# A change to a kernel

A Trainium2 kernel in raw Bass. Each change is traced through the code before it is run; then its result is given, and at the end why.

## The inputs

From the reference program:

~~~python
kernel_name = 'mk_prb_d2_jaxref_r8_d4d57d'
~~~

The reference program's inputs, by name, type and shape:

~~~text
L0_attn_X: float32 [8, 256, 128]
L0_attn_ln_g: float32 [128]
L0_attn_ln_b: float32 [128]
L0_attn_W_up1: float32 [256, 128]
L0_attn_conv_w: float32 [256, 1, 4]
L0_attn_conv_b: float32 [256]
L0_attn_W_ll: float32 [288, 256]
L0_attn_b_ll: float32 [288]
L0_attn_A_log: float32 [256, 16]
L0_attn_W_up2: float32 [256, 128]
L0_attn_W_down: float32 [128, 256]
L0_attn_b_down: float32 [128]
L0_ffn_Wr: float32 [128, 8]
L0_ffn_W1: float32 [8, 128, 512]
L0_ffn_b1: float32 [8, 512]
L0_ffn_W2: float32 [8, 512, 128]
L0_ffn_b2: float32 [8, 128]
L1_attn_Wq: float32 [8, 16, 16]
L1_attn_Wk: float32 [8, 16, 16]
L1_attn_Wv: float32 [8, 16, 16]
L1_attn_W1: float32 [128, 128]
L1_attn_W2: float32 [128, 128]
L1_attn_gn_w: float32 [128]
L1_attn_gn_b: float32 [128]
L1_ffn_Wr: float32 [128, 16]
L1_ffn_br: float32 [16]
L1_ffn_W1: float32 [16, 128, 512]
L1_ffn_b1: float32 [16, 512]
L1_ffn_W2: float32 [16, 512, 128]
L1_ffn_b2: float32 [16, 128]
~~~

## The kernel

This version passes the check below. Parts that the changes do not touch are left out, as marked.

~~~python
from contextlib import ExitStack
import concourse.bass as bass
from concourse import mybir
F32 = mybir.dt.float32
BF16 = mybir.dt.bfloat16
I32 = mybir.dt.int32
U32 = mybir.dt.uint32
ALU = mybir.AluOpType
ACT = mybir.ActivationFunctionType
AX = mybir.AxisListType
P = 128
NB, L = 8, 256
T = NB * L
NT = T // P
CH = 512
NC = T // CH
DI, N, K = 256, 16, 4
NH2 = DI // P
LP = L + K
HID = 512
HC = HID // P
E0, KTOP = 8, (T * 2) // 8
E1 = 16
SLOTT = 48
SLOTS = SLOTT * P
YLAG = 6
LAG = 3
HEADS, HD = 8, 16
SC = 384
EPS = 1e-5
ROW1 = P + 2
ROW = P + E0
PB = HID + P
ROUNDS = 16
class Chain:
    def __init__(self, eng, sem):
        self.eng, self.sem, self.n, self.calls = eng, sem, 0, 0
    def __call__(self, ins):
        ins.then_inc(self.sem, 1)
        self.n = self.n + 1
        self.calls += 1
        self.eng.wait_ge(self.sem, self.n)
    def more(self, ins):
        ins.then_inc(self.sem, 1)
        self.n = self.n + 1
        self.calls += 1
    def loop(self, i, per):
        self.start, self.per, self.calls = self.n, per, 0
        self.n = self.start + i * per
    def end(self, count):
        assert self.calls == self.per, self.calls
        self.n = self.start + count * self.per
def layer_pair(nc, x, cf, mask_d, bits_i, bits_f, cols, conv_t, w_up1, w_up2, w_ll, a_log, a_log_t, w_down,
               wr0, w1_0, w2_0, b2_0, wq, wk, wv, wg, wo, wr1, br1, w1_1, w2_1, b_1, out):
    ctx = ExitStack()
    with ctx:
        def sb(name, shape, dt=F32):
            return ctx.enter_context(nc.sbuf_tensor(name, shape, dt))
        def sem(name):
            return ctx.enter_context(nc.semaphore(name))
        bank = [ctx.enter_context(nc.psum_tensor(f"bank{i}", [P, 512], F32)) for i in range(8)]
# ... lines 62 to 101 left out
        NCOL = cols.shape[1]
# ... lines 103 to 150 left out
        rows = nc.dram_tensor("token_rows", [T, ROW], F32, kind="Internal").ap()
        moe = nc.dram_tensor("expert_sums", [T, P], F32, kind="Internal").ap()
# ... lines 153 to 183 left out
        xd = nc.dram_tensor("slots_in", [SLOTS, ROW1], F32, kind="Internal").ap()
# ... lines 185 to 204 left out
        S = {n: sem(n) for n in names}
        block = ctx.enter_context(nc.Block())
        def expert_steps(stages):
            for s in range(E0 + 3):
                for lag, f in stages:
                    if 0 <= s - lag < E0:
                        f(s - lag)
        Z2_BANK = (4, 5, 6, 1)
        def slot_steps(eng, stages):
            def step(t, u):
                for lag, f in stages:
                    k = t - lag
                    if not isinstance(k, int) or 0 <= k < SLOTT:
                        f(k, (u - lag) % 8)
            for t in range(8):
# ... lines 220 to 225 left out
        def later(k, n):
            return not isinstance(k, int) or k >= n
        dve_at = {}
        @block.vector
        def _(dve):
            link = Chain(dve, S["dve_link"])
            V = nc.vector
            def bc(ap, n):
                return ap[:, :, None].broadcast_to([P, NT, n])
            def norm_stats(source, nth, q):
                for t in range(4 * q, 4 * q + 4):
                    link.more(V.bn_stats(bn[:, t, 0:6], source[:, t, :]))
                dve.wait_ge(S["dve_link"], link.n)
                for t in range(4 * q, 4 * q + 4):
                    link.more(V.bn_aggr(bn[:, t, 6:8], bn[:, t, 0:6]))
                dve.wait_ge(S["dve_link"], link.n)
                link(V.tensor_scalar(bn[:, 4 * q:4 * q + 4, 8], bn[:, 4 * q:4 * q + 4, 7], EPS, None, ALU.add))
                dve_at[nth, q] = link.n
            def normalize(dst, source, nth, q):
                dve.wait_ge(S["norm_root"], 4 * nth + q + 1)
                link(V.reciprocal(bn[:, 4 * q:4 * q + 4, 10], bn[:, 4 * q:4 * q + 4, 9]))
                for t in range(4 * q, 4 * q + 4):
                    link.more(V.tensor_scalar(dst[:, t, :], source[:, t, :], bn[:, t, 6:7], bn[:, t, 10:11],
                                              ALU.subtract, ALU.mult))
                dve.wait_ge(S["dve_link"], link.n)
                dve.sem_inc(S["norm_ready"], 1)
            def normalize_by(q):
                dve.wait_ge(S["norm_root"], 4 + q + 1)
                t = slice(4 * q, 4 * q + 4)
                link(V.reciprocal(bn[:, t, 10], bn[:, t, 9]))
                V.scalar_tensor_tensor(out=bn[:, t, 11], in0=bn[:, t, 6], scalar=-1.0, in1=bn[:, t, 10],
                                       op0=ALU.mult, op1=ALU.mult).then_inc(S["shift_ready"], 1)
            z2 = hbuf[:, 0, :, :].rearrange("p c (q d) -> p (c q) d", d=P)
            norms = {0: (xn, acc), 1: (z2, xn)}
            for nth, q, part in ((0, 0, 0), (0, 1, 0), (0, 0, 1), (0, 2, 0), (0, 1, 1), (0, 3, 0), (0, 2, 1), (1, 0, 0),
                                 (0, 3, 1), (1, 1, 0), (1, 0, 1), (1, 2, 0), (1, 1, 1), (1, 3, 0), (1, 2, 1), (1, 3, 1)):
                dst, source = norms[nth]
                if part and nth:
                    normalize_by(q)
                elif part:
                    normalize(dst, source, nth, q)
                else:
                    if nth == 0:
                        dve.wait_ge(S[f"ld_x{q}"], 16)
                    norm_stats(source, nth, q)
            dve.sem_inc(S["dve_done"], 2)
            def softmax_less_max(E, ready, count, ps, nth):
                s = sc[:, :, 0:E]
                dve.wait_ge(S[ready], count)
                link(V.tensor_reduce(sm[:, 0, :], ps, AX.X, ALU.max))
                link(V.tensor_tensor(s, ps, bc(sm[:, 0, :], E), ALU.subtract))
                dve_at[nth] = link.n
            def softmax_scale(E, nth):
                s = sc[:, :, 0:E]
                dve.wait_ge(S["sm_exp"], nth)
                link(V.tensor_reduce(sm[:, 1, :], s, AX.X, ALU.add))
                link(V.reciprocal(sm[:, 2, :], sm[:, 1, :]))
                link(V.tensor_tensor(s, s, bc(sm[:, 2, :], E), ALU.mult))
# ... lines 284 to 286 left out
            def per_e(ap):
                return ap[:, None, :].broadcast_to([P, NT, E0])
# ... lines 289 to 318 left out
            def part(c):
                return delta[:, c % 2, c // 2 * CH:(c // 2 + 1) * CH]
            def positive(c):
                dve.wait_ge(S["abs_r"], c + 1)
                V.tensor_scalar(part(c), bank[c % 4][:, :], colv[:, C_BD + c % 2:C_BD + c % 2 + 1], 0.0, ALU.add, ALU.max
                                ).then_inc(S["sp_free"], 1)
            def rounded(c):
                dve.wait_ge(S["exp_r"], c + 1)
                V.tensor_scalar(rests[c], exps[c], 1.0, -1.0, ALU.add, ALU.add).then_inc(S["w_less_1"], 1)
            dve.wait_ge(S["rows_x"], 16)
            dve.wait_ge(S["sum_ready"], 1)
            def running(out_, total, within):
                link(V.memset(tmp8[:, 0, 0:1, :], 0.0))
                link(V.tensor_copy(tmp8[:, 0, 1:NT, :], total[:, 0:NT - 1, :]))
                cur = 0
                for d in (1, 2, 4, 8):
                    V.tensor_copy(tmp8[:, 1 - cur, 0:d, :], tmp8[:, cur, 0:d, :]).then_inc(S["dve_link"], 1)
                    link.n += 1
                    link(V.tensor_tensor(tmp8[:, 1 - cur, d:NT, :], tmp8[:, cur, d:NT, :], tmp8[:, cur, 0:NT - d, :], ALU.add))
                    cur = 1 - cur
                link(V.tensor_tensor(out_, tmp8[:, cur, :, :], within, ALU.add))
# ... lines 340 to 389 left out
            def mult(b, s):
                n2, h = s // 2, s % 2
                dve.wait_ge(S["cbc_ready"], b * 8 + n2 + 1)
                dve.wait_ge(S["ab_free"], b * 16 + (s + 9))
                for r in range(2):
                    n = 2 * n2 + r
                    m = V.scalar_tensor_tensor(out=zb[:, s % 8, r, :], in0=zb[:, s % 8, r, :], scalar=inva[:, h, n:n + 1],
                                               in1=bank[4][:, r * L:(r + 1) * L], op0=ALU.mult, op1=ALU.mult)
                m.then_inc(S["p_ready"], 1)
            def finish(b, par):
                dve.wait_ge(S["m_evac"], b + 1)
                if later(b, 2):
                    dve.wait_ge(S["dn_ready"], b + 1)
                link(V.tensor_tensor(yg[:, par, :, :], xm[:, :, bass.ds(b * L, L)], mcur[:, par, :, :], ALU.mult))
                dve.wait_ge(S["p_free"], b * 16 + (16 + 8))
                yf = yg[:, par, :, :].rearrange("p h l -> p (h l)")
                link(V.tensor_tensor(yf, bank[5][:, :], yf, ALU.subtract))
                dve.sem_inc(S["y_free"], 1)
                V.tensor_tensor(yg[:, par, :, :], yg[:, par, :, :], gate[:, :, bass.ds(b * L, L)], ALU.mult).then_inc(S["yg_ready"], 1)
            def main(b, par):
                for s in range(16):
# ... lines 411 to 419 left out
                    elif later(b, 1):
                        mult(b - 1, 15)
                    if s == 4 and later(b, 1):
                        finish(b - 1, 1 - par)
            main(0, 0)
# ... lines 425 to 437 left out
            def one_hot(e):
                if e > 1:
                    dve.wait_ge(S["cp_ready"], e - 1)
                V.tensor_tensor(hot[:, e % 2, :, :], iota_p[:, None, :].broadcast_to([P, NT, P]),
                                place[:, :, e:e + 1].broadcast_to([P, NT, P]), ALU.is_equal).then_inc(S["hot_ready"], 1)
            def indices(e):
                dve.wait_ge(S["cp_ready"], e + 1)
                pair = bank[7][:, 0:8].rearrange("p (q c) -> p q c", c=2)
                link(V.tensor_reduce(idxf, pair, AX.X, ALU.add))
                V.tensor_copy(idx[:, 4 * e:4 * e + 4], idxf).then_inc(S["id_ready"], 1)
            def gated(e):
                dve.wait_ge(S["d_ready"], e + 1)
                if e > 1:
                    dve.wait_ge(S["added"], 64 * (e - 1))
                y = ye[:, e % 2, :, :]
                link(V.tensor_tensor(y, bank[4 + e % 2][:, :].rearrange("p (q d) -> p q d", q=4),
                                     b2b[:, e % 2, None, :].broadcast_to([P, 4, P]), ALU.add))
                V.tensor_tensor(y, y, xg[:, e % 4, :, P + e:P + e + 1].broadcast_to([P, 4, P]), ALU.mult).then_inc(S["ye_ready"], 1)
            expert_steps(((0, one_hot), (0, indices), (3, gated)))
            dve.sem_inc(S["layer0"], 1)
            def layer0_sum(q):
                dve.wait_ge(S[f"moe_in{q}"], 16)
                link(V.tensor_tensor(acc[:, 4 * q:4 * q + 4, :], acc[:, 4 * q:4 * q + 4, :], xn[:, 4 * q:4 * q + 4, :], ALU.add))
# ... lines 461 to 477 left out
            def best(half):
                for t in range(8 * half, 8 * half + 8):
                    link.more(V.max(mx8[:, t, :], sc[:, t, :]))
                dve.wait_ge(S["dve_link"], link.n)
            def best_index(half):
                for t in range(8 * half, 8 * half + 8):
                    link.more(V.max_index(ix8[:, t, :], mx8[:, t, :], sc[:, t, :]))
                dve.wait_ge(S["dve_link"], link.n)
            def chosen(w):
                link(V.tensor_copy(ixf[:, w, :], ix8[:, :, w]))
                link(V.tensor_tensor(oh[w], iota_e[:, None, :].broadcast_to([P, NT, E1]),
                                     ixf[:, w, :, None].broadcast_to([P, NT, E1]), ALU.is_equal))
            def either():
                link(V.tensor_tensor(mkb[:, :, :], oh[0], oh[1], ALU.add))
                dve.sem_inc(S["dve_done"], 1)
            def before():
                dve.wait_ge(S["pe_done"], 12)
                link(V.memset(pre[0][:, 0:1, :], 0.0))
                link(V.tensor_copy(pre[0][:, 1:NT, :], total[:, 0:NT - 1, :]))
            def double(cur, d):
                link(V.tensor_copy(pre[1 - cur][:, 0:d, :], pre[cur][:, 0:d, :]))
                link(V.tensor_tensor(pre[1 - cur][:, d:NT, :], pre[cur][:, d:NT, :], pre[cur][:, 0:NT - d, :], ALU.add))
            ti = inc8[:, 0, :]
            def tiles():
                link(V.tensor_tensor(esm[:, 0, :], pre[0][:, NT - 1, :], total[:, NT - 1, :], ALU.add))
                link(V.tensor_scalar(ti, esm[:, 0, :], float(P - 1), None, ALU.add))
                link(V.tensor_scalar(ti, ti, 7, None, ALU.logical_shift_right))
                link(V.tensor_copy(esm[:, 1, :], ti))
                link(V.memset(esm[:, 2, :], 1.0))
            def tile_sums():
                link(V.tensor_tensor_scan(esm[:, 3, :], esm[:, 2, :], esm[:, 1, :], 0.0, ALU.mult, ALU.add))
                link(V.tensor_tensor(esm[:, 4, :], esm[:, 3, :], esm[:, 1, :], ALU.subtract))
                link(V.tensor_scalar(esm[:, 4, :], esm[:, 4, :], float(P), None, ALU.mult))
            def slot_numbers():
                link(V.tensor_tensor(pre[0], pre[0], within, ALU.add))
                link(V.tensor_tensor(pre[0], pre[0], esm[:, 4, None, :].broadcast_to([P, NT, E1]), ALU.add))
            def slots(w):
                link(V.tensor_tensor(oh[w], oh[w], pre[0], ALU.mult))
                link(V.tensor_reduce(ixf[:, w, :], oh[w], AX.X, ALU.add))
                link(V.tensor_copy(slot[:, w, :], ixf[:, w, :]))
            def tile_experts():
                link(V.tensor_tensor(ek, iota_k[:, :, None].broadcast_to([P, SLOTT, E1]),
                                     esm[:, 3, None, :].broadcast_to([P, SLOTT, E1]), ALU.is_ge))
            def tile_experts2():
                link(V.tensor_reduce(ekf[:, :], ek, AX.X, ALU.add))
                link(V.tensor_scalar(eidx[:, :], ekf[:, :], float(E1 - 1), None, ALU.min))
                dve.sem_inc(S["dve_done"], 1)
            def route(b, h):
                if b == 0:
                    if h == 1:
                        softmax_scale(E1, 2)
                    if h in (3, 4):
                        best(h - 3)
                    if h in (5, 6):
                        best_index(h - 5)
                    if h == 7:
                        chosen(0)
                if b == 1:
                    if h == 0:
                        chosen(1)
                    if h == 1:
                        either()
                    if h == 5:
                        before()
                    if h == 6:
                        double(0, 1)
                    if h == 7:
                        double(1, 2)
                if b == 2:
                    if h == 0:
                        double(0, 4)
                    if h == 1:
                        double(1, 8)
                    if h == 2:
                        tiles()
                    if h == 3:
                        tile_sums()
                    if h == 4:
                        slot_numbers()
                    if h in (5, 6):
                        slots(h - 5)
                    if h == 7:
                        dve.sem_inc(S["dve_done"], 1)
                        tile_experts()
                if b == 3 and h == 0:
                    tile_experts2()
            def decay(b, h):
                dve.wait_ge(S["s_ready"], b * 8 + (h + 1))
                dve.wait_ge(S["pm_free"], b * 8 + (h + 5))
                V.tensor_tensor(pbuf[:, h % 4, :], bank[h % 4][:, 0:SC], maskd[:, h, :], ALU.mult).then_inc(S["pm_ready"], 1)
            for b in range(4):
                for h in range(HEADS):
                    decay(b, h)
                    route(b, h)
            with dve.Fori(0, NB - 4) as i:
                for h in range(HEADS):
                    decay(i + 4, h)
            dve.sem_inc(S["dve_done"], 1)
            for q in range(4):
                o = slice(q * CH, (q + 1) * CH)
                rt = hbuf[:, 1, 2 + q % 2, :]
                dve.wait_ge(S["gate_sb"], q + 1)
                link.more(V.tensor_scalar(oT[:, o], oT[:, o], colv[:, C_GB:C_GB + 1], None, ALU.add))
                dve.wait_ge(S["groot"], q + 1)
                link(V.reciprocal(rt, rt))
                link(V.tensor_tensor(rt, bank[q][:, :], rt, ALU.mult))
                V.scalar_tensor_tensor(out=oT[:, o], in0=rt, scalar=colv[:, C_GW:C_GW + 1], in1=oT[:, o],
                                       op0=ALU.mult, op1=ALU.add).then_inc(S["dve_done"], 1)
            for q in range(4):
                dve.wait_ge(S["pe_done"], 13 + q)
                t = acc[:, 4 * q:4 * q + 4, :].rearrange("p t d -> p (t d)")
                V.tensor_tensor(t, t, bank[q][:, :], ALU.add).then_inc(S["dve_done"], 1)
            def h_out(k, u):
                dve.wait_ge(S["hT_ps"], k + 1)
                if later(k, 2):
                    dve.wait_ge(S["y_ps"], k - 1)
                V.tensor_copy(hT[:, u % 2, :], bank[2 + u % 2][:, :]).then_inc(S["hT_sb"], 1)
            def y_out(k, u):
                dve.wait_ge(S["y_ps"], k + 1)
                if later(k, 4):
                    dve.wait_ge(S["added1"], k * 16 - 48)
                V.tensor_scalar(ys[:, u % 4, :], bank[6 + u % 2][:, 0:P], xs[:, u, P + 1:P + 2], None, ALU.mult).then_inc(S["y_sb"], 1)
            slot_steps(dve, ((2, h_out), (LAG, y_out)))
        @block.sync
        def _(sp):
            xv = x.rearrange("(t p) d -> p t d", p=P)
            for q in range(4):
                sp.dma_start(acc[:, 4 * q:4 * q + 4, :], xv[:, 4 * q:4 * q + 4, :]).then_inc(S[f"ld_x{q}"], 16)
            sp.dma_start(ident[:, :], cf[:, 0:P]).then_inc(S["ld_i"], 16)
            sp.dma_start(wr0s[:, :], wr0).then_inc(S["ld_r"], 16)
            for dst, src in ((bis[:, :, :, :], bits_i), (bfs[:, :, :, :], bits_f)):
                sp.dma_start(dst, src).then_inc(S["ld_s"], 16)
            for dst, src in ((colv[:, :], cols), (cfs[:, :], cf[:, P:P + 514]),
                             (abar[:, 0:4, :, :].rearrange("p a b l -> p (a b l)"), cf[:, P + 514:])):
                sp.dma_start(dst, src).then_inc(S["ld_c"], 16)
            for k in range(K):
                sp.dma_start(convb[:, k, :], conv_t[k, :].partition_broadcast(P)).then_inc(S["ld_w"], 16)
            for dst, src in ((wup1, w_up1), (wup2, w_up2),
                             (wll[:, :, :], w_ll.rearrange("(h p) e -> p h e", p=P)),
                             (wdn[:, :, :], w_down.rearrange("(h p) e -> p h e", p=P)),
                             (nega[:, :, :], a_log.rearrange("(h p) n -> p h n", p=P)),
                             (invat[:, :], a_log_t)):
                sp.dma_start(dst, src).then_inc(S["ld_w"], 16)
            def weights1(e):
                if e > 1:
                    sp.wait_ge(S["u_ready"], (e - 1) * HC)
                sp.dma_start(w1b[:, e % 2, :], w1_0[e, :, :]).then_inc(S[f"w1_in{e % 2}"], 16)
            def weights2(e):
                if e > 1:
                    sp.wait_ge(S["ye_ready"], e - 1)
                for dst, src in ((w2b[:, e % 2, :, :].rearrange("p c d -> p (c d)"), w2_0[e, :, :]),
                                 (b2b[:, e % 2, :], b2_0[e, :].partition_broadcast(P))):
                    sp.dma_start(dst, src).then_inc(S[f"w2_in{e % 2}"], 16)
            for e in range(2):
                weights1(e)
                weights2(e)
            sp.wait_ge(S["norm_ready"], 4)
            sp.dma_start(rows.rearrange("(t p) r -> p t r", p=P)[:, :, 0:P], xn[:, :, :]).then_inc(S["rows_x"], 16)
            sp.wait_ge(S["gates_ready"], 1)
            sp.dma_start(rows.rearrange("(t p) r -> p t r", p=P)[:, :, P:ROW], gts[:, :, :]).then_inc(S["rows_g"], 16)
            sp.wait_ge(S["dve_done"], 7)
            for dst, src in ((latef[:, 0:HEADS * SC + 2 * P], mask_d), (wqs, wq), (wks, wk), (wvs, wv), (wgs, wg), (wos, wo),
                             (wr1s, wr1), (br1s, br1[0, :].partition_broadcast(P))):
                sp.dma_start(dst, src).then_inc(S["ld_late"], 16)
            def resident(q):
                e = slice(4 * q, 4 * q + 4)
                sp.dma_start(w1r[:, e, :], w1_1.rearrange("e p h -> p e h")[:, e, :]).then_inc(S["ld_w1"], 16)
                sp.dma_start(w2r[:, e, :, :].rearrange("p e c d -> p e (c d)"),
                             w2_1.rearrange("e p h -> p e h")[:, e, :]).then_inc(S["ld_w1"], 16)
            weights1(2)
            for e in range(2, E0):
                if e + 1 < E0:
                    weights1(e + 1)
                weights2(e)
                if e < 6:
                    resident(e - 2)
            sp.wait_ge(S["added"], 64 * E0)
            for q in range(4):
                sp.dma_start(xn[:, 4 * q:4 * q + 4, :], moe.rearrange("(t p) d -> p t d", p=P)[:, 4 * q:4 * q + 4, :]
                             ).then_inc(S[f"moe_in{q}"], 16)
            sp.wait_ge(S["layer0"], 1)
            sp.dma_start(bias1, b_1).then_inc(S["ld_b"], 16)
            sp.wait_ge(S["b_split"], 1)
            sp.wait_ge(S["gv_ready"], 4)
            for part, src in enumerate((bhi, bmid, blo)):
                sp.dma_start(b1p[part:part + 1, :, :], src[:, 0:HID]).then_inc(S["ld_bp"], 16)
                sp.dma_start(b2p[part:part + 1, :, :], src[:, HID:PB]).then_inc(S["ld_bp"], 16)
            sp.wait_ge(S["scattered"], 33 * 16)
            sp.wait_ge(S["gate_ps"], 4)
            def load(k, u):
                if not isinstance(k, int):
                    sp.wait_ge(S["added1"], k * 16 - 112)
                sp.dma_start(xs[:, u, :], xd[bass.ds(k * P, P), :]).then_inc(S[f"xs_in{u}"], 16)
            for u in range(8):
                load(u, u)
            for q in range(4):
                sp.wait_ge(S["dve_done"], 17 + q)
                sp.dma_start(out.rearrange("(t p) d -> p t d", p=P)[:, 4 * q:4 * q + 4, :], acc[:, 4 * q:4 * q + 4, :]
                             ).then_inc(S["sum_out"], 16)
            with sp.Fori(0, SLOTT // 8 - 1) as i:
                for u in range(8):
                    load(i * 8 + (8 + u), u)
            sp.wait_ge(S["added1"], SLOTT * 16)
            sp.wait_ge(S["sum_out"], 64)
        @block.tensor
        def _(pe):
            pe.wait_ge(S["ld_i"], 16)
            def transpose_norm(src, ready, first, quarters=range(4)):
                for q in quarters:
                    pe.wait_ge(S["norm_ready"], ready + q + 1)
                    for r in range(4):
                        m = pe.transpose(bank[first + q][:, r * P:(r + 1) * P], src[:, 4 * q + r, :], ident[:, :])
                    m.then_inc(S["ps_ready"], 1)
            for q in range(5):
                if q < 4:
                    transpose_norm(xn, 0, 0, (q,))
                if q:
                    pe.wait_ge(S["ps_free"], q)
                    if q == 1:
                        pe.wait_ge(S["ld_r"], 16)
                    for t in range(4 * q - 4, 4 * q):
                        m = pe.matmul(bank[7][:, t * E0:(t + 1) * E0], xnT[:, t * P:(t + 1) * P], wr0s[:, :], start=True, stop=True)
            m.then_inc(S["pe_done"], 1)
            z2 = hbuf[:, 0, :, :].rearrange("p c (q d) -> p (c q) d", d=P)
            for q in range(4):
                pe.wait_ge(S["norm2_ready"], q + 1)
                for r in range(4):
                    m = pe.transpose(bank[Z2_BANK[q]][:, r * P:(r + 1) * P], z2[:, 4 * q + r, :], ident[:, :])
                m.then_inc(S["ps_ready"], 1)
            pe.wait_ge(S["ld_w"], 10 * 16)
            pe.wait_ge(S["wconv_ready"], 1)
            pe.wait_ge(S["ps_free"], 8)
            def count(i):
                pe.wait_ge(S["cnt_in"], i + 1)
                pe.matmul(bank[5][:, 0:3 * P], onesb[:, :], cmp3[:, :, :, :].rearrange("p c t e -> p (c t e)"),
                          start=True, stop=True).then_inc(S["cnt_out"], 1)
            def count_ties(k):
                pe.wait_ge(S["cnt_in"], ROUNDS + 1 + k)
                if k == 0:
                    pe.matmul(bank[5][:, 0:P], onesb[:, :], cmpb, start=True, stop=True).then_inc(S["cnt_out"], 1)
                else:
                    of = eqb[:, :, :] if k == 1 else chb
                    pe.matmul(bank[5][:, 0:P], onesb[:, :], of, start=True, stop=True)
                    pe.matmul(bank[6][:, 0:P], ltri[:, :], of, start=True, stop=True).then_inc(S["cnt_out"], 1)
            with pe.Fori(0, NC) as j:
                for q in range(4):
                    pe.wait_ge(S["psd_free"], j * 4 + q + 1)
                    h = q % 2
                    if q < 2:
                        for k in range(K):
                            if q == 0 and k in (0, 3) or q == 1 and k == 2:
                                count(j * 4 + (k // 3 if q == 0 else 2))
                            m = pe.matmul(bank[q][:, :], wconv[:, k, h * P:(h + 1) * P],
                                          z2p[:, bass.ds(j * 2, 2), k:k + L], start=(k == 0), stop=(k == K - 1))
                    else:
                        m = pe.matmul(bank[q][:, :], wup2[:, h * P:(h + 1) * P],
                                      z2p[:, bass.ds(j * 2, 2), K - 1:K - 1 + L], start=True, stop=True)
                    m.then_inc(S["psd_ready"], 1)
                    if q == 3:
                        count(j * 4 + 3)
            pe.wait_ge(S["psd_free"], 4 * NC + 4)
            for c in range(8):
                j, h = c // 2, c % 2
                if c > 3:
                    pe.wait_ge(S["sp_free"], c - 3)
                for kh in range(NH2):
                    m = pe.matmul(bank[c % 4][:, :], wll[:, kh, h * P:(h + 1) * P], xm[:, kh, j * CH:(j + 1) * CH],
                                  start=(kh == 0), stop=(kh == NH2 - 1))
                m.then_inc(S["sp_ps"], 1)
                if 0 < c < 4:
                    count_ties(c - 1)
            DW, CB_, Y, M0, M1 = bank[0:4], bank[4], bank[5], bank[6], bank[7]
            def pro1(b, par):
                pe.wait_ge(S["xcur_ready"], b + 1)
                if not (isinstance(b, int) and b == 0):
                    pe.wait_ge(S["m_evac"], b)
                    pe.wait_ge(S["pro_bte"], b)
                    pe.wait_ge(S["dn_evac"], b - 1) if not (isinstance(b, int) and b == 1) else None
                for c in range(2):
                    for h in range(NH2):
                        pe.transpose(M0[:, c * DI + h * P:c * DI + (h + 1) * P], xcur[:, par, h, c * P:(c + 1) * P], ident[:, :])
                for w in range(2):
                    for h in range(NH2):
                        m = pe.matmul(M1[0:N, w * L:(w + 1) * L], wll[:, h, DI + w * N:DI + (w + 1) * N],
                                      xcur[:, par, h, :], start=(h == 0), stop=(h == NH2 - 1))
                m.then_inc(S["pro_x"], 1)
            def pro2(b, par):
                pe.wait_ge(S["pro_xe"], b + 1)
                pe.sem_inc(S["pe_past"], 1)
                for c in range(2):
                    m = pe.transpose(M0[:, c * N:(c + 1) * N], bcur[:, par, c * P:(c + 1) * P], ident[0:N, 0:N])
                m.then_inc(S["pro_bt"], 1)
            def pro3(b, par):
                pe.wait_ge(S["cb_ready"], b + 1)
                for h in range(NH2):
                    m = pe.matmul(M1[:, h * L:(h + 1) * L], invat[:, h * P:(h + 1) * P], cb[:, par, :], start=True, stop=True)
                m.then_inc(S["m_ready"], 1)
            def down(b, par, last):
                pe.wait_ge(S["yg_ready"], b + 1)
                pe.wait_ge(S["pro_bte"], 8 if last else b + 3)
                for h in range(NH2):
                    m = pe.matmul(M0[:, 0:L], wdn[:, h, :], yg[:, par, h, :], start=(h == 0), stop=(h == NH2 - 1))
                m.then_inc(S["dn_ready"], 1)
            def y_sum(b, s):
                n2, h = s // 2, s % 2
                pe.wait_ge(S["q_ready"], b * 16 + s + 1)
                if s == 0:
                    pe.wait_ge(S["y_free"], b + 1)
                pe.matmul(Y[:, h * L:(h + 1) * L], ident[:, :], zb[:, s % 8, 0, :], start=(s == 0), stop=(s == 15),
                          skip_group_check=True).then_inc(S["p_free"], 1)
            def c_rows(b, par, n2):
                pe.wait_ge(S["p_ready"], b * 16 + 2 * n2 + 2)
                for r in range(2):
                    m = pe.matmul(CB_[:, r * L:(r + 1) * L], selb[:, 2 * n2 + r, :], csp[:, par, :], start=True, stop=True)
                m.then_inc(S["cbc_ready"], 1)
            def main(b, par, more):
                first = isinstance(b, int) and b == 0
                pe.wait_ge(S["csp_lo"], b + 1)
                for s in range(16):
                    n2, h = s // 2, s % 2
                    if h == 0:
                        pe.wait_ge(S["bd_ready"], b * 8 + n2 + 1)
                    pe.wait_ge(S["ab_free"], b * 16 + s + 5)
                    o = DW[s % 4][:, :].rearrange("p (n t) -> p n t", n=2)
                    pe.matmul(o[:, :, 0:P + 1], xT[:, par, 0, h * P:(h + 1) * P], bd[:, par, 0, 2 * n2:2 * n2 + 2, :],
                              start=True, stop=False, skip_group_check=True)
                    pe.matmul(o[:, :, P:L], xT[:, par, 1, h * P:(h + 1) * P], bd[:, par, 1, 2 * n2:2 * n2 + 2, 0:P],
                              start=False, stop=True, skip_group_check=True).then_inc(S["dw_ready"], 1)
                    if h == 1 and s > 1:
                        c_rows(b, par, n2 - 1)
                    elif h == 1 and not first:
                        c_rows(b - 1, 1 - par, 7)
                    if s >= YLAG:
                        y_sum(b, s - YLAG)
                    elif not first:
                        y_sum(b - 1, s + 16 - YLAG)
                    if more:
                        if s == 1:
                            pro1(b + 1, 1 - par)
                        if s == 4:
                            pro2(b + 1, 1 - par)
                        if s == 8:
                            pro3(b + 1, 1 - par)
                    if s == 10 and not first:
                        down(b - 1, 1 - par, not more)
            pe.wait_ge(S["dve_link"], dve_at["search"])
            pro1(0, 0)
            pro2(0, 0)
            pe.wait_ge(S["dve_link"], dve_at["inva"])
            pro3(0, 0)
            pe.wait_ge(S["sp_free"], 8)
            main(0, 0, True)
            with pe.Fori(0, 3) as i:
                main(i * 2 + 1, 1, True)
                main(i * 2 + 2, 0, True)
            main(7, 1, False)
            c_rows(7, 1, 7)
            for s in range(16 - YLAG, 16):
                y_sum(7, s)
            pe.wait_ge(S["dn_evac"], 8)
            pe.wait_ge(S["yg_ready"], 8)
            for h in range(NH2):
                m = pe.matmul(M0[:, 0:L], wdn[:, h, :], yg[:, 1, h, :], start=(h == 0), stop=(h == NH2 - 1))
            m.then_inc(S["dn_ready"], 1)
            pe.wait_ge(S["dn_evac"], 9)
            ymt = z2p[:, :, :].rearrange("p b l -> p (b l)")
            for q in range(4):
                pe.wait_ge(S["dve_done"], 3 if q < 2 else 2 + q)
                for r in range(4):
                    t = 4 * q + r
                    m = pe.transpose(bank[q % 2][:, r * P:(r + 1) * P], ymt[:, t * P:(t + 1) * P], ident[:, :])
                m.then_inc(S["pe_done"], 1)
            def compact(e):
                pe.wait_ge(S["hot_ready"], e + 1)
                if e:
                    pe.wait_ge(S["id_ready"], e)
                else:
                    pe.wait_ge(S["dn_evac"], 9)
                for t in range(NT):
                    m = pe.matmul(bank[7][:, 0:8], hot[:, e % 2, t, :], tokp[:, t, e, :, :], start=(t == 0), stop=(t == NT - 1))
                m.then_inc(S["cp_ready"], 1)
            def turn_rows(e):
                pe.wait_ge(S[f"xg_in{e % 4}"], 64 * (e // 4 + 1))
                if e:
                    pe.wait_ge(S["xg_sb"], e)
                for q in range(4):
                    m = pe.transpose(bank[6][:, q * P:(q + 1) * P], xg[:, e % 4, q, 0:P], ident[:, :])
                m.then_inc(S["xg_ps"], 1)
            def up0(e):
                pe.wait_ge(S[f"w1_in{e % 2}"], 16 * (e // 2 + 1))
                pe.wait_ge(S["xg_sb"], e + 1)
                for c in range(HC):
                    if e:
                        pe.wait_ge(S["h_ready"], (e - 1) * HC + c + 1)
                    else:
                        pe.wait_ge(S["dve_done"], 7)
                    pe.matmul(bank[c][:, :], w1b[:, e % 2, c * P:(c + 1) * P], xgT[:, e % 2, :], start=True, stop=True
                              ).then_inc(S["u_ready"], 1)
            def down0(e):
                pe.wait_ge(S[f"w2_in{e % 2}"], 32 * (e // 2 + 1))
                pe.wait_ge(S["h_ready"], (e + 1) * HC)
                if e > 1:
                    pe.wait_ge(S["ye_ready"], e - 1)
                for q in range(4):
                    for c in range(HC):
                        m = pe.matmul(bank[4 + e % 2][:, q * P:(q + 1) * P], hbuf[:, e % 2, c, q * P:(q + 1) * P],
                                      w2b[:, e % 2, c, :], start=(c == 0), stop=(c == HC - 1))
                m.then_inc(S["d_ready"], 1)
            expert_steps(((2, up0), (0, compact), (1, turn_rows), (3, down0)))
            pe.wait_ge(S["ld_late"], 8 * 16)
            for q in range(5):
                if q < 4:
                    transpose_norm(xn, 4, 0, (q,))
                if q:
                    for t in range(4 * q - 4, 4 * q):
                        pe.wait_ge(S["ps_free"], 9 + min(t // 3, 3))
                        m = pe.matmul(bank[t // 3][:, t % 3 * (P + E1):(t % 3 + 1) * (P + E1)], xnT[:, t * P:(t + 1) * P], wvr,
                                      start=True, stop=True)
                        if t % 3 == 2 or t == NT - 1:
                            m.then_inc(S["pe_done"], 1)
            pe.wait_ge(S["act_link"], 6)
            def choices():
                pe.wait_ge(S["dve_done"], 9)
                pe.matmul(bank[5][:, 0:NT * E1], ltri[:, :], mkb[:, :, :], start=True, stop=True)
                pe.matmul(bank[5][:, NT * E1:2 * NT * E1], onesb[:, :], mkb[:, :, :], start=True, stop=True
                          ).then_inc(S["pe_done"], 1)
            def project(b, par):
                if not (isinstance(b, int) and b == 0):
                    pe.wait_ge(S["qk_sb"], b)
                pe.sem_inc(S["pe_past"], 1)
                for w, o in ((wqs, 0), (wks, L)):
                    m = pe.matmul(bank[4][:, o:o + L], w, xnT[:, bass.ds(b * L, L)], start=True, stop=True)
                m.then_inc(S["qk_ps"], 1)
            def scores(b, par, h):
                if h == 0:
                    pe.wait_ge(S["qk_sb"], b + 1)
                pe.wait_ge(S["pm_ready"], b * 8 + (h + 1))
                pe.matmul(bank[h % 4][:, 0:L], kT[:, par, 0:P], qm[:, par, h, :], start=True, stop=True)
                pe.matmul(bank[h % 4][:, L:SC], kT[:, par, P:L], qm[:, par, h, P:L], start=True, stop=True
                          ).then_inc(S["s_ready"], 1)
            def retain(b, par, h):
                if h == 0:
                    pe.wait_ge(S["r_free"], b + 1)
                pe.wait_ge(S["pm_ready"], b * 8 + (h + 5))
                o = bank[6 + par]
                pe.matmul(o[:, 0:L], vm[par][:, 0, h, :], pbuf[:, h % 4, 0:L], start=(h == 0), stop=False, skip_group_check=True)
                pe.matmul(o[:, P:L], vm[par][:, 1, h, :], pbuf[:, h % 4, L:SC], start=False, stop=(h == HEADS - 1),
                          skip_group_check=True).then_inc(S["pm_free"], 1)
            def attend(b, par, more):
                for h in range(HEADS):
                    scores(b, par, h)
                    if h >= 3:
                        retain(b, par, h - 3)
                    elif not (isinstance(b, int) and b == 0):
                        retain(b - 1, 1 - par, h + 5)
                    if h == 4 and more:
                        project(b + 1, 1 - par)
                    if h == 4 and isinstance(b, int) and b == 1:
                        choices()
            project(0, 0)
# ... lines 938 to 945 left out
            def gate_in(q):
                if q > 1:
                    pe.wait_ge(S["gate_sb"], q - 1)
                else:
                    pe.wait_ge(S["r_free"], NB + 2)
                pe.matmul(bank[6 + q % 2][:, :], wgs, xnT[:, q * CH:(q + 1) * CH], start=True, stop=True).then_inc(S["gate_ps"], 1)
            def variance(q):
                pe.wait_ge(S["gsq_ready"], q + 1)
                if q > 1:
                    pe.wait_ge(S["groot"], q - 1)
                pe.matmul(bank[4 + q % 2][:, :], average, hbuf[:, 1, q % 2, :], start=True, stop=True).then_inc(S["gv_ready"], 1)
# ... lines 957 to 973 left out
            def expert(k):
                return pe.value_load(eidx[0:1, bass.ds(k, 1)], min_val=0, max_val=E1 - 1)
            def turn_x(k, u):
                pe.wait_ge(S[f"xs_in{u}"], (k - u) * 2 + 16)
                if later(k, 2):
                    pe.wait_ge(S["xT_sb"], k - 1)
                pe.transpose(bank[4 + u % 2][:, 0:P], xs[:, u, 0:P], ident[:, :]).then_inc(S["xT_ps"], 1)
            held = {}
            def fetch(k, u):
                held["up"] = expert(k)
            def up(k, u):
                e = held["up"]
                if later(k, 2):
                    pe.wait_ge(S["h_sb"], k - 1)
                pe.wait_ge(S["xT_sb"], k + 1)
                pe.sem_inc(S["pe_past"], 1)
                pe.matmul(bank[u % 2][:, :], onesb[0:3, :], b1p[:, bass.ds(e, 1), :], start=True, stop=False)
                pe.matmul(bank[u % 2][:, :], xsT[:, u % 2, :], w1r[:, bass.ds(e, 1), :], start=False, stop=True
                          ).then_inc(S["h_ps"], 1)
            def turn_h(k, u):
                pe.wait_ge(S["h_sb"], k + 1)
                if later(k, 2):
                    pe.wait_ge(S["hT_sb"], k - 1)
                for c in range(HC):
                    m = pe.transpose(bank[2 + u % 2][:, c * P:(c + 1) * P], hs[:, u % 2, c * P:(c + 1) * P], ident[:, :])
                m.then_inc(S["hT_ps"], 1)
            def down(k, u):
                e = expert(k)
                if later(k, 2):
                    pe.wait_ge(S["y_sb"], k - 1)
                pe.wait_ge(S["hT_sb"], k + 1)
                pe.sem_inc(S["pe_past"], 1)
                pe.matmul(bank[6 + u % 2][:, 0:P], onesb[0:3, :], b2p[:, bass.ds(e, 1), :], start=True, stop=False)
                for c in range(HC):
                    m = pe.matmul(bank[6 + u % 2][:, 0:P], hT[:, u % 2, c * P:(c + 1) * P], w2r[:, bass.ds(e, 1), c, :],
                                  start=False, stop=(c == HC - 1))
                m.then_inc(S["y_ps"], 1)
            slot_steps(pe, ((1, fetch), (0, turn_x), (1, up), (2, turn_h), (LAG, down)))
        @block.scalar
        def _(act):
            link = Chain(act, S["act_link"])
            def norm_root(nth, q):
                act.wait_ge(S["dve_link"], dve_at[nth, q])
                nc.scalar.activation(bn[:, 4 * q:4 * q + 4, 9], bn[:, 4 * q:4 * q + 4, 8], ACT.Sqrt).then_inc(S["norm_root"], 1)
            def turned_out(q, first):
                act.wait_ge(S["ps_ready"], first + q + 1)
                nc.scalar.activation(xnT[:, q * CH:(q + 1) * CH], bank[q][:, :], ACT.Copy).then_inc(S["ps_free"], 1)
            def turned2_out(q):
                act.wait_ge(S["ps_ready"], 4 + q + 1)
                nc.scalar.activation(z2p[:, 2 * q:2 * q + 2, K - 1:K - 1 + L], bank[Z2_BANK[q]][:, :].rearrange("p (b l) -> p b l", b=2),
                                     ACT.Identity, scale=colv[:, C_LNG:C_LNG + 1], bias=colv[:, C_LNB:C_LNB + 1]
                                     ).then_inc(S["ps_free"], 1)
            for q in range(4):
                norm_root(0, q)
            def second_norm(q):
                act.wait_ge(S["shift_ready"], q + 1)
                for t in range(4 * q, 4 * q + 4):
                    m = nc.scalar.activation(z2[:, t, :], xn[:, t, :], ACT.Identity, scale=bn[:, t, 10:11], bias=bn[:, t, 11:12])
                m.then_inc(S["norm2_ready"], 1)
# ... lines 1033 to 1054 left out
            with act.Fori(0, NC) as j:
                for q in range(4):
# ... lines 1057 to 1059 left out
                    if q < 2:
                        nc.scalar.activation(xm[:, h, bass.ts(j, CH)], bank[q][:, :], ACT.Silu,
                                             bias=colv[:, C_CB + h:C_CB + h + 1]).then_inc(S["psd_free"], 1)
                    else:
                        nc.scalar.activation(gate[:, h, bass.ts(j, CH)], bank[q][:, :], ACT.Silu).then_inc(S["psd_free"], 1)
            for c in range(9):
# ... lines 1066 to 1072 left out
            def pro_a(b, par):
                act.wait_ge(S["pro_x"], b + 1)
                if not (isinstance(b, int) and b < 2):
                    act.wait_ge(S["dw_ready"], b * 16 - 16)
                    act.wait_ge(S["cb_ready"], b - 1)
# ... lines 1078 to 1087 left out
            def pro_b(b, par):
                act.wait_ge(S["pro_bt"], b + 1)
                if not (isinstance(b, int) and b < 2):
                    act.wait_ge(S["bd_ready"], b * 8 - 8)
                nc.scalar.activation(btok[:, par, :, :].rearrange("p c n -> p (c n)"), bank[6][:, 0:2 * N], ACT.Copy
                                     ).then_inc(S["pro_bte"], 1)
                act.wait_ge(S["csp_r"], b + 1)
                nc.scalar.activation(csp[32:32 + N, par, :], cres[:, 0, :], ACT.Copy).then_inc(S["csp_mid"], 1)
                act.wait_ge(S["csp_r2"], b + 1)
                nc.scalar.activation(csp[64:64 + N, par, :], cres[:, 1, :], ACT.Copy).then_inc(S["csp_lo"], 1)
            def pro_c(b, par):
                act.wait_ge(S["m_ready"], b + 1)
                if not (isinstance(b, int) and b < 2):
                    act.wait_ge(S["yg_ready"], b - 1)
                nc.scalar.activation(mcur[:, par, :, :].rearrange("p h l -> p (h l)"), bank[7][:, :], ACT.Copy
                                     ).then_inc(S["m_evac"], 1)
            ymt = z2p[:, :, :].rearrange("p b l -> p (b l)")
            def down_a(b, par):
                act.wait_ge(S["dn_ready"], b + 3)
                act.sem_inc(S["act_past"], 1)
                nc.scalar.activation(ymt[:, bass.ds(b * L, L)], bank[6][:, 0:L], ACT.Identity,
                                     bias=colv[:, C_DN:C_DN + 1]).then_inc(S["dn_evac"], 1)
            def main(b, par, more):
                for s in range(16):
# ... lines 1112 to 1118 left out
                    m.then_inc(S["ab_ready"], 1)
                    if s == 13 and not (isinstance(b, int) and b == 0):
                        down_a(b - 1, 1 - par)
                    if more:
# ... lines 1123 to 1142 left out
            def gelus(e):
                if e > 1:
                    act.wait_ge(S["d_ready"], e - 1)
                for c in range(HC):
                    act.wait_ge(S["u_ready"], e * HC + c + 1)
                    k = C_B10 + e * HC + c
                    nc.scalar.activation(hbuf[:, e % 2, c, :], bank[c][:, :], ACT.Gelu, bias=colv[:, k:k + 1]
                                         ).then_inc(S["h_ready"], 1)
            def rows_out(e):
                act.wait_ge(S["xg_ps"], e + 1)
                if e > 1:
                    act.wait_ge(S["u_ready"], (e - 1) * HC)
                nc.scalar.activation(xgT[:, e % 2, :], bank[6][:, :], ACT.Copy).then_inc(S["xg_sb"], 1)
# ... lines 1156 to 1167 left out
            def qk_out(b, par):
                act.wait_ge(S["qk_ps"], b + 1)
                if not (isinstance(b, int) and b < 2):
                    act.wait_ge(S["pm_free"], b * 8)
                act.sem_inc(S["act_past"], 1)
# ... lines 1173 to 1181 left out
            def ret_out(b, par):
                act.wait_ge(S["pm_free"], b * 8 + 16)
                act.sem_inc(S["act_past"], 1)
                nc.scalar.activation(retT[:, bass.ds(b * L, L)], bank[6 + par][:, 0:L], ACT.Copy).then_inc(S["r_free"], 1)
# ... lines 1186 to 1200 left out
            def square(q):
                act.wait_ge(S["gc_ready"], q + 1)
                if q > 1:
                    act.wait_ge(S["gv_ready"], q - 1)
                nc.scalar.activation(hbuf[:, 1, q % 2, :], bank[q][:, :], ACT.Square).then_inc(S["gsq_ready"], 1)
            def root(q):
                act.wait_ge(S["gv_ready"], q + 1)
                if q > 1:
                    act.wait_ge(S["dve_done"], 11 + q)
                nc.scalar.activation(hbuf[:, 1, 2 + q % 2, :], bank[4 + q % 2][:, :], ACT.Sqrt, bias=colv[:, C_EPS:C_EPS + 1]
                                     ).then_inc(S["groot"], 1)
# ... lines 1212 to 1217 left out
            def x_out(k, u):
                act.wait_ge(S["xT_ps"], k + 1)
                if later(k, 2):
                    act.wait_ge(S["h_ps"], k - 1)
                nc.scalar.activation(xsT[:, u % 2, :], bank[4 + u % 2][:, 0:P], ACT.Copy).then_inc(S["xT_sb"], 1)
            def relu(k, u):
                act.wait_ge(S["h_ps"], k + 1)
                if later(k, 2):
                    act.wait_ge(S["hT_ps"], k - 1)
                nc.scalar.activation(hs[:, u % 2, :], bank[u % 2][:, :], ACT.Relu).then_inc(S["h_sb"], 1)
            slot_steps(act, ((0, x_out), (1, relu)))
        @block.gpsimd
        def _(pool):
# ... lines 1231 to 1253 left out
            def pro_x(b, par):
                if not (isinstance(b, int) and b < 2):
                    pool.wait_ge(S["pro_x"], b - 1)
                pool.sem_inc(S["pool_past"], 1)
                nc.gpsimd.tensor_copy(xcur[:, par, :, :], xm[:, :, bass.ds(b * L, L)]).then_inc(S["xcur_ready"], 1)
            def pro_c(b, par):
                pool.wait_ge(S["csp_hi"], b + 1)
                if not (isinstance(b, int) and b == 0):
                    pool.wait_ge(S["csp_lo"], b)
                nc.gpsimd.tensor_tensor(cres[:, 0, :], ccur[:, par, :], csp[0:N, par, :], ALU.subtract).then_inc(S["csp_r"], 1)
                if not (isinstance(b, int) and b == 0):
                    pool.wait_ge(S["m_ready"], b)
                nc.gpsimd.tensor_tensor(cb[:, par, :], ccur[:, par, :], bcur[:, par, :], ALU.mult).then_inc(S["cb_ready"], 1)
            def pro_m(b, par):
                pool.wait_ge(S["csp_mid"], b + 1)
                pool.sem_inc(S["pool_past"], 1)
                nc.gpsimd.tensor_copy(cmid[:, :], cres[:, 0, :]).then_inc(S["pool_link"], 1)
                pool.wait_ge(S["pool_link"], b + link.n + 1)
                nc.gpsimd.tensor_tensor(cres[:, 1, :], cres[:, 0, :], cmid[:, :], ALU.subtract).then_inc(S["csp_r2"], 1)
            def pro_bd(b, par, n2):
                if n2 == 0:
                    pool.wait_ge(S["pro_bte"], b + 1)
                    if not (isinstance(b, int) and b < 2):
                        pool.wait_ge(S["dw_ready"], b * 16 - 16)
                n = slice(2 * n2, 2 * n2 + 2)
                for c in range(2):
                    m = nc.gpsimd.tensor_tensor(bd[:, par, c, n, :], bid[:, None, :].broadcast_to([P, 2, P + 1]),
                                                btok[:, par, c, n, None].broadcast_to([P, 2, P + 1]), ALU.mult)
                m.then_inc(S["bd_ready"], 1)
            def main(b, par, more):
                for s in range(16):
# ... lines 1285 to 1287 left out
                    if more:
                        if s == 3:
                            pro_c(b + 1, 1 - par)
                        if s == 5:
                            pro_m(b + 1, 1 - par)
                        if s == 8 and not (isinstance(b, int) and b == 6):
                            pro_x(b + 2, par)
                        if s >= 7 and s % 2:
                            pro_bd(b + 1, 1 - par, (s - 7) // 2)
                    if s in (1, 3, 5):
# ... lines 1298 to 1315 left out
            def gather(e):
                pool.wait_ge(S["id_ready"], e + 1)
                if e > 3:
                    pool.wait_ge(S["ye_ready"], e - 3)
                for q in range(4):
                    nc.gpsimd.indirect_dma_start(
                        out=xg[:, e % 4, q, :], out_offset=None, in_=rows,
                        in_offset=bass.IndirectOffsetOnAxis(ap=idx[:, 4 * e + q:4 * e + q + 1], axis=0)
                        ).then_inc(S[f"xg_in{e % 4}"], 16)
            def add(e):
                pool.wait_ge(S["ye_ready"], e + 1)
                if e:
                    pool.wait_ge(S["added"], 64 * e)
                for q in range(4):
                    nc.gpsimd.indirect_dma_start(
                        out=moe, out_offset=bass.IndirectOffsetOnAxis(ap=idx[:, 4 * e + q:4 * e + q + 1], axis=0),
                        in_=ye[:, e % 2, q, :], in_offset=None, compute_op=ALU.add).then_inc(S["added"], 16)
# ... lines 1333 to 1354 left out
            def add1(k, u):
                pool.wait_ge(S["y_sb"], k + 1)
                if later(k, 1):
                    pool.wait_ge(S["added1"], k * 16)
                pool.sem_inc(S["pool_past"], 1)
                nc.gpsimd.indirect_dma_start(
                    out=out, out_offset=bass.IndirectOffsetOnAxis(ap=xs[:, u, P:P + 1].bitcast(I32), axis=0),
                    in_=ys[:, u % 4, :], in_offset=None, compute_op=ALU.add, bounds_check=T - 1, oob_is_err=False
                    ).then_inc(S["added1"], 16)
            pool.wait_ge(S["sum_out"], 64)
            slot_steps(pool, ((4, add1),))
def kernel(**inputs):
# ... lines 1367 to 1379 left out
    cf = np.concatenate([ident, bid, np.ones((P, P), f), np.triu(np.ones((P, P), f), 1),
                         np.tile(np.arange(P, dtype=f), (P, 1)), np.arange(P, dtype=f)[:, None], sel.reshape(P, -1)], axis=1)
# ... lines 1382 to 1389 left out
    def rounds(three):
        return np.tile((unit[:, None] * np.array(three))[None, :, :, None], (P, 1, 1, E0))
# ... lines 1392 to 1406 left out
    def blocks(w):
        o = np.zeros((P, P), f)
        for h in range(HEADS):
            o[h * HD:(h + 1) * HD, h * HD:(h + 1) * HD] = w[h]
        return o
# ... lines 1412 to 1423 left out
    ins = {k: nc.dram_tensor(f"in_{k}", v.shape, mybir.dt.from_np(v.dtype), kind="ExternalInput").ap()
           for k, v in arrays.items()}
    out = nc.dram_tensor("out_x", [T, P], F32, kind="ExternalOutput").ap()
# ... lines 1427 to 1430 left out
~~~

## The check

Each version is built for the chip and then run in the instruction-level simulator with its race detector on. The run must end, and the outputs must be finite and agree with the reference within bounds. A version can fail by a data race, a semaphore race, a deadlock, NaN or inf, wrong values, a read of memory that it has not written, or a refusal by the build. The simulator fills memory that was never written with NaN and refuses most reads of bytes that still belong to an earlier tile.

## Change 1, to the kernel above

~~~diff
--- before.py
+++ after.py
@@ -725,16 +725,14 @@
                     h = q % 2
                     if q < 2:
                         for k in range(K):
-                            if q == 0 and k in (0, 3) or q == 1 and k == 2:
-                                count(j * 4 + (k // 3 if q == 0 else 2))
+                            if q * K + k in (0, 2, 5, 7):
+                                count(j * 4 + (0, 2, 5, 7).index(q * K + k))
                             m = pe.matmul(bank[q][:, :], wconv[:, k, h * P:(h + 1) * P],
                                           z2p[:, bass.ds(j * 2, 2), k:k + L], start=(k == 0), stop=(k == K - 1))
                     else:
                         m = pe.matmul(bank[q][:, :], wup2[:, h * P:(h + 1) * P],
                                       z2p[:, bass.ds(j * 2, 2), K - 1:K - 1 + L], start=True, stop=True)
                     m.then_inc(S["psd_ready"], 1)
-                    if q == 3:
-                        count(j * 4 + 3)
             pe.wait_ge(S["psd_free"], 4 * NC + 4)
             for c in range(8):
                 j, h = c // 2, c % 2
~~~

### Trace

1. The diff, in order.
- First hunk, guard line: inside `with pe.Fori(0, NC) as j`, the test `q == 0 and k in (0, 3) or q == 1 and k == 2` becomes `q * K + k in (0, 2, 5, 7)`. The argument of `count` becomes `j * 4 + (0, 2, 5, 7).index(q * K + k)`. It touches when PE waits on `cnt_in`, writes bank 5, reads `cmp3` and increments `cnt_out`.
- Same hunk, removal: `if q == 3: count(j * 4 + 3)` goes. The fourth count of a trip moves from after the q=3 matmul into the q=1 convolution.
- No buffer, shape or semaphore is added.

2. Does each round still occur exactly once, in order? K = 4. For q=0, `q * K + k` runs 0..3 and hits 0 and 2, giving rounds 0 and 1. For q=1 it runs 4..7 and hits 5 (k=1) and 7 (k=3), giving rounds 2 and 3. For q=2,3 the branch is not entered, because the guard sits under `if q < 2`.
Trip j=0 issues counts 0,1,2,3. Trip j=2 issues 8,9,10,11. Trip j=3 issues 12..15. NC = 2048/512 = 4, so there are 16 calls, equal to `ROUNDS = 16`. The old placement gave 0, 1 (`k // 3`), 2, 3. Same sequence.

3. Do waits and increments still agree? `count(i)` waits `cnt_in >= i + 1` and increments `cnt_out` once. In trip 3 the waits are 13, 14, 15, 16, and `cnt_out` ends at 16. `count_ties(0)` then waits `ROUNDS + 1 + 0` = 17, the next value. Totals seen by other engines do not change, and no new incrementer appears, so no wait can be met by a different increment than before.

4. Does bank 5 interfere with an open convolution group? Count 1 now falls between k=1 and k=2 of bank 0; count 2 between k=0 and k=1 of bank 1; count 3 between k=2 and k=3 of bank 1. The count's matmul uses `start=True` on `bank[5][:, 0:3 * P]`: 384 fp32 columns, 1536 bytes of one 2 KiB bank. The Trainium skill's PSUM page states that a first matmul clears the bits only of the bank holding its output, over the quadrants written. Banks 0 and 1 keep theirs, so `start=(k == 0)` followed by accumulation still sums four taps.

5. Can a count overwrite bank 5 while another engine reads its earlier result, or read `cmp3` while it is refilled? Every count still begins with `pe.wait_ge(S["cnt_in"], i + 1)`. Which DVE lines raise `cnt_in` is in the omitted span, but the handshake is keyed on the round alone, not on the convolution index. Moving the call earlier in PE's stream leaves the wait in front of the matmul. Bank 5 was also a z2 target (`Z2_BANK = (4, 5, 6, 1)`); `pe.wait_ge(S["ps_free"], 8)` stands before the loop and covers that evacuation.

6. Could the earlier blocking make a cycle? Counts 1, 2 and 3 of a trip now hold PE before more of that trip's work. At j=0, count 3 stalls before q=1 k=3, so PE has sent only `psd_ready` 1. A cycle needs the producer of `cnt_in` 4 to wait for `psd_ready` 2 or more, or for a later PE increment.
The printed consumer of the convolution banks is ACT: Silu into `xm` or `gate`, then `psd_free`. The printed part of its loop raises no `cnt_in`. ACT can drain bank 0 after `psd_ready` 1 without count 3.
The DVE search lines are left out. The printed waits for `rows_x` and `sum_ready` stand after the omitted search lines, and `positive` and `rounded` serve the later softplus stage through `abs_r` and `exp_r`. No printed wait links a search round to the Silu outputs; this remains the one unseen dependence.

7. Do the `psd_free` waits still open? PE waits `j * 4 + q + 1`; the final wait is `4 * NC + 4` = 20, while the loop's Silus give 16, so 4 credits precede the loop. At j=1, q=0 the wait is 5: the first Silu of trip 0 answers it, and that needs only `psd_ready` 1. Nothing removed carried a wait that guarded banks 0..3.

8. Are the operands legal? Same matmul operands, same bank; the index is a Python integer added to `j * 4`, as before. `.index` is evaluated only when the guard has found the value.

9. Weighing: the riskiest spot is the early count 3, which blocks PE in the middle of bank 1's group. `pe.wait_ge(S["cnt_in"], i + 1)` keeps it ordered, and the printed lines show no path from the search back to q=1..3. The forecast is a pass, with the residual risk a deadlock through the omitted search lines.

Verdict before the run: it passes the check (chance of passing: 93 in 100).

### Result

The version passed the check.

## Why change 1 passed

A near version deadlocked:

~~~text
DeadlockException: Deadlock detected!
simulate(): machine quiescent with 22 timeline(s) still parked — deadlock:
  Core 0: PE waits for DVE, DVE waits for PE.
  The program has branches, so an instruction said to be still to come may never run.
  Core 0: PE is stuck at I-2383 (Matmult, kernel.py:712): cnt_in (Sem192) is 3 and must be >= 4. DVE I-245 (EventSemaphore, just before kernel.py:303) adds 1 on each pass of its loop, and DVE is stuck in that loop at I-341; 6 more instructions would add to it.
[cut]
~~~

From that version to this one:

~~~diff
--- before.py
+++ after.py
@@ -727,5 +727,5 @@
                         for k in range(K):
                             if q * K + k in (0, 2, 5, 7):
-                                count(j * 4 + (q * K + k + 1) // 2 - (q * K + k) // 7)
+                                count(j * 4 + (0, 2, 5, 7).index(q * K + k))
                             m = pe.matmul(bank[q][:, :], wconv[:, k, h * P:(h + 1) * P],
                                           z2p[:, bass.ds(j * 2, 2), k:k + L], start=(k == 0), stop=(k == K - 1))
~~~

The likeliest break is the round number passed to `count`. It sets the wait `pe.wait_ge(S["cnt_in"], i + 1)`, while `cnt_out` rises by only one per call, so the arguments must run 0, 1, 2, 3 in each trip. The guard admits `q * K + k` = 0, 2, 5, 7, and `(0, 2, 5, 7).index(q * K + k)` gives exactly 0, 1, 2, 3. With NC = 4 that makes 16 rounds, and `count_ties(0)` next waits for 17.

The near version differs only in that argument. Its formula gives 0, 1, 3 (6 // 2 - 0) and 3 (8 // 2 - 1). The third call of trip 0 therefore waits for `cnt_in` 4 after two counts. The message shows just that: `cnt_in` is 3 and must be at least 4, with PE and DVE waiting on each other. DVE is likely waiting for the third `cnt_out`; its line is not printed.

Two more things hold. The count writes bank 5 with `start=True`, and by the Trainium skill's PSUM page this clears written-bits only in that bank, so the open groups in banks 0 and 1 keep theirs. The removed call after q=3 is replaced by the one before k=3 of q=1. The deciding rule, one round per count in order, comes from the code; the message confirms it.

On a chip. No chip run of this version is shown, and a pass in the simulator leaves that open.

The trace in hindsight. The forecast was right. Step 2 decided it, by listing the rounds as 0, 1, 2, 3 and finding 16 calls; step 3 matched them to the waits. Steps 5 and 6 leaned on left-out DVE lines: that the handshake follows the round alone, and that no search round waits for `psd_ready` 2 or later. Step 6 said so itself. Step 7's four credits before the loop are inferred from 20 - 16, since those increments are not printed. The pass settles, in the simulator, that the earlier count 3 makes no cycle and that bank 5 and `cmp3` stay ordered. The near version's message also supports step 5's handshake: `cnt_in` had reached 3 with two counts issued.

To carry over. When calls in a counted handshake are moved and their round number is recomputed, evaluate the new expression at every guarded position and compare each wait with the increments possible by then.
